# A change to a kernel

A Trainium2 kernel in Tile for eight cores. Each change is traced through the code before it is run; then its result is given, and at the end why.

## The inputs

From the reference program:

~~~python
kernel_name = 'mk_xattn_ffn_d1_seqx_r4_db638b'
~~~

The reference program's inputs, by name, type and shape, before any split over the cores:

~~~text
x: bfloat16 [16, 256, 256]
ctx_1024: bfloat16 [16, 256, 256]
L0_xattn_igate_kernel: bfloat16 [768, 8]
L0_xattn_igate_bias: bfloat16 [8]
L0_xattn_fgate_kernel: bfloat16 [768, 8]
L0_xattn_fgate_bias: bfloat16 [8]
L0_xattn_outnorm_weight: bfloat16 [8, 32]
L0_ffn_w12: bfloat16 [8, 1024, 256]
L0_ffn_w3: bfloat16 [8, 256, 512]
L0_ffn_gate_w: bfloat16 [8, 256]
~~~

## The kernel

This version passes the check below. Parts that the changes do not touch are left out, as marked.

~~~python
import math
from contextlib import ExitStack
import concourse.bass as bass
import concourse.tile as tile
from concourse import mybir
from concourse.libnrt import PhysicalAddress, get_dma_mask_from_physical, logical_to_physical_core_id
BF = mybir.dt.bfloat16
F32 = mybir.dt.float32
U32 = mybir.dt.uint32
I32 = mybir.dt.int32
ALU = mybir.AluOpType
ACT = mybir.ActivationFunctionType
AX = mybir.AxisListType
ENG = mybir.EngineType
GROUPS = [list(range(8))]
MESH = ("core_a", "core_b", "hbm")
C = 64
def input_shard_spec():
    return {
        "x": (MESH, None, None),
        "ctx_1024": (MESH, None, None),
        "L0_ffn_w12": (MESH, None, None),
        "L0_ffn_w3": (MESH, None, None),
    }
WEIGHT = {
    k: w for w, ks in {
        -121.5: "1.1st4",
        -118.0: "1.0st1",
        -117.5: "1.1.xT",
        -110.5: "1.1st1",
        -103.5: "1.hd2",
        -95.0: "0.pp",
        -94.5: "1.hd1",
        -92.0: "0.most",
        -88.0: "1.0sbm",
        -83.0: "1.0st4 1.dd",
        -82.5: "1.0hs",
        -81.5: "1.sc1 1.0.Gw",
        -80.0: "1.1.x1",
        -78.5: "1.1.xln",
        -77.5: "1.sc3",
        -70.0: "1.0.xT",
        -69.0: "1.1.Gw 0.si1",
        -68.0: "1.posm",
        -67.5: "1.Ya2",
        -66.5: "0.0.gtp 1.hd7",
        -64.5: "1.Ya0 1.Yb2",
        -64.0: "1.Yb3 0.tw",
        -61.5: "1.hd5",
        -59.0: "1.sc0",
        -58.0: "1.1hp",
        -55.0: "1.Yb1",
        -54.0: "1.o 0.dd",
        -53.5: "1.pv1",
        -51.0: "1.hd3",
        -50.5: "1.Ya3 1.mxix",
        -49.0: "1.pq1",
        -48.5: "1.0.xln",
        -46.5: "0.si6",
        -45.5: "1.0.x1",
        -43.5: "1.hd0",
        -43.0: "1.hd6 1.pv2",
        -41.5: "1.pq3 1.1hs",
        -41.0: "1.1.n3",
        -40.5: "1.pv3 1.1.hw 0.si0",
        -39.0: "1.pp 1.0.n4",
        -37.0: "0.h10",
        -36.5: "1.0.red",
        -34.5: "0.si7",
        -33.5: "1.1sbm",
        -32.5: "1.0.hw",
        -32.0: "1.1.n4",
        -31.0: "1.0hp 1.0.vr",
# ... lines 74 to 110 left out
        -1.0: "1.ex1 aT1",
        -0.5: "1.y1 1.xg10 1.0.gtp",
        2.0: "1.h13 0.hd1",
        3.5: "0.y0",
# ... lines 115 to 124 left out
        12.0: "0.y1",
        13.0: "1.1.gtp over",
        14.5: "1.rs2_4 1.rh_2 wT2",
        15.5: "1.h15",
# ... lines 129 to 136 left out
        23.0: "1.ga01",
        24.0: "0.1.Gw",
        24.5: "1.1sp",
        25.0: "1.ey0 1.Cm1 0.h05",
        25.5: "1.sps",
        27.0: "0.held 1.ex3",
        27.5: "0.GT 1.pm1",
        29.0: "1.h10",
        30.0: "1.0.sq 1.Cm0",
# ... lines 146 to 152 left out
        37.5: "1.y0",
        39.0: "0.1.gtp",
        39.5: "1.nb",
        40.0: "1.pm0",
# ... lines 157 to 165 left out
        51.0: "1.pm3",
        51.5: "1.GT",
        52.0: "1.ey3",
        52.5: "0.Cm1 1.1.xps",
# ... lines 170 to 209 left out
        113.0: "1.si7",
        113.5: "0.0.Gw",
        115.0: "0.sc3",
        115.5: "0.ex2",
# ... lines 214 to 256 left out
class Plan:
    LAT = {"P": 0.2, "A": 0.13, "D": 0.13, "G": 0.15}
    def __init__(self, banks, free):
        self.banks = {k: [0.0] * n for k, n in banks.items()}
        self.free = dict(free)
        self.ops, self.tiles, self.hints, self.boost = {}, {}, [], {}
    def op(self, name, eng, fn, deps=(), acq=(), uses=(), at=0.0, tail=0.0, every=False):
        assert name not in self.ops, name
        for tag, tile in acq:
            self.tiles[tile] = dict(tag=tag, users=set())
            uses = (*uses, tile)
        self.ops[name] = dict(eng=eng, fn=fn, deps=list(deps), acq=acq, uses=uses, at=at, tail=tail, every=every)
    def run(self):
# ... lines 270 to 280 left out
        def path(n):
            if n not in memo:
                memo[n] = ops[n]["tail"] + min(ops[n]["eng"].values()) + 0.13 + max((path(m) for m in succ[n]), default=0.0)
            return memo[n]
# ... lines 285 to 289 left out
        while todo:
            cand = []
            for n in todo:
# ... lines 293 to 300 left out
                if o["every"]:
                    st = max([t, max(self.free.values()) - 1.0] + [end[d] for d in o["deps"]])
                    best = (st, "D", min(o["eng"].values()))
                for e, dur in () if o["every"] else o["eng"].items():
                    last = [end_ + 0.15 for u in o["uses"] for e_, end_ in self.tiles[u].get("last", {}).items() if e_ != e]
                    st = max([t, *last, self.free[e]] + [end[d] + (self.LAT[eng_of[d]] if eng_of[d] != e else 0.1 * (e != "P")) for d in o["deps"]])
                    if best is None or st + dur < best[0] + best[2]:
                        best = (st, e, dur)
                cand.append((best, n))
            assert cand, todo
            t0 = min(c[0][0] for c in cand)
            (st, e, dur), n = max((c for c in cand if c[0][0] <= t0 + 0.1), key=lambda c: memo[c[1]])
            for (s2, e2, d2), m in cand:
                if e2 == e and memo[m] > memo[n] and s2 < st + 0.5 * dur:
                    (st, e, dur), n = (s2, e2, d2), m
            o = ops[n]
            for tag, tile in o["acq"]:
# ... lines 318 to 321 left out
            if e == "P":
                self.idle(st - self.free[e])
            o["fn"](e, 0.0)
            self.free[e] = end[n] = st + dur
            if o["every"]:
                for k in self.free:
                    self.free[k] = max(self.free[k] + dur, st)
            eng_of[n] = e
            todo.remove(n)
            for u in o["uses"]:
                x = self.tiles[u]
                x["users"].discard(n)
                x.setdefault("last", {})[e] = st + dur
                x["end"] = max(x.get("end", 0.0), st + dur)
                if not x["users"]:
                    self.banks[x["tag"]][x["slot"]] = x["end"] + 0.1
def kernel(tc, ins, outs):
    nc = tc.nc
    V, S, G, T = nc.vector, nc.scalar, nc.gpsimd, nc.tensor
# ... lines 341 to 343 left out
    HL = 0.5 * math.log(32.0)
# ... lines 345 to 352 left out
    ):
        x_sb = cp.tile([128, 4, 256], BF, name="x_sb")
        c_sb = cp.tile([128, 4, 256], BF, name="c_sb")
        wraw = cp.tile([128, 2, 6, 8], BF, name="wraw")
        w12_sb = cp.tile([128, 8, 256], BF, name="w12_sb")
        w3_sb = cp.tile([128, 2, 512], BF, name="w3_sb")
        braw = cp.tile([48, 1], BF, name="braw")
        ow_sb = cp.tile([128, 256], BF, name="ow_sb")
        gw_sb = cp.tile([8, 256], BF, name="gw_sb")
# ... lines 362 to 381 left out
        dif = cp.tile([128, 128], F32, name="dif")
        iotaC = cp.tile([128, C], BF, name="iotaC")
        iota8 = cp.tile([128, 2, 8], F32, name="iota8")
        d16 = cp.tile([128, 16], F32, name="d16")
        ident = cp.tile([128, 128], BF, name="ident")
        identf = cp.tile([128, 128], F32, name="identf")
        neg = cp.tile([128, 4, 128], BF, name="neg")
        tri = cp.tile([128, 128], BF, name="tri")
        cen = cp.tile([128, 128], BF, name="cen")
        bm = cp.tile([128, 4], F32, name="bm")
        zero = cp.tile([128, 1], F32, name="zero")
        ones = cp.tile([128, 1], BF, name="ones")
        most = cp.tile([1, 2], I32, name="most")
        over = cp.tile([1, 1], I32, name="over")
        sel16 = cp.tile([128, 16], F32, name="sel16")
        sel = cp.tile([128, 16, 128], BF, name="sel")
        m2 = cp.tile([128, 256], BF, name="m2")
        wz = cp.tile([128, 2, 6, 48], BF, name="wz")
        bias = cp.tile([48, 1], F32, name="bias")
        v1 = cp.tile([128, 4, 8, 33], BF, name="v1")
        cTm = [cp.tile([128, 4, 2, 256], BF, name=f"cTm{b}") for b in range(2)]
        sb_ = [cp.tile([128, 2, 4, 33], BF, name=f"sb{b}") for b in range(2)]
        st6 = cp.tile([128, 4, 6], F32, name="st6")
        mv = cp.tile([128, 4, 2], F32, name="mv")
        lnv = cp.tile([128, 4], F32, name="lnv")
        rs = cp.tile([128, 4], F32, name="rs")
        q_sb = cp.tile([128, 4, 256], BF, name="q_sb")
        cT = [cp.tile([128, 2, 256], BF, name=f"cT{b}") for b in range(2)]
        qT = [cp.tile([128, 2, 256], BF, name=f"qT{b}") for b in range(2)]
        wT = [cp.tile([128, 1024], BF, name=f"wT{k}") for k in range(3)]
        wall = [cp.tile([128, 8, 1024], BF, name=f"wall{k}") for k in range(3)]
        af = cp.tile([16, 256], F32, name="af")
        mf = cp.tile([16, 256], F32, name="mf")
        ef = cp.tile([16, 256], F32, name="ef")
        lf = cp.tile([16, 256], F32, name="lf")
        cs = cp.tile([16, 256], F32, name="cs")
        av = cp.tile([16, 256], F32, name="av")
        mm = cp.tile([16, 256], F32, name="mm")
        rr = cp.tile([16, 4, 128], F32, name="rr")
        gsb = cp.tile([48, 256], F32, name="gsb")
        aT = cp.tile([128, 2, 16], F32, name="aT")
        wf = cp.tile([128, 4, 16], F32, name="wf")
        gsum = cp.tile([8, 1], F32, name="gsum")
        gwc = cp.tile([8, 256], F32, name="gwc")
        gwT = cp.tile([128, 2, 8], F32, name="gwT")
        o_sb = [cp.tile([128, 2, 256], BF, name=f"o_sb{b}") for b in range(2)]
        oall = [cp.tile([128, 8, 512], BF, name=f"oall{b}") for b in range(2)]
        cc = stack.enter_context(
            tc.collective(replica_groups=GROUPS, shared_outs=[w[:] for w in wall] + [o[:] for o in oall], sems=5)
        )
        def send_weights(k):
            inc = cc.remote_dma_broadcast_einops(wall[k][:], wT[k][:], remote_sem=cc.sems[k], repeat="R p f -> S p R f")
            cc.wait_inc(cc.sems[k], inc, acquire=[wall[k][:]])
        def transp(ps, src, b):
            for dt in range(2):
                for st in range(2):
                    T.transpose(ps[:, dt, 128 * st : 128 * st + 128], src[:, 2 * b + st, 128 * dt : 128 * dt + 128], ident[:])
        def masked_keys(t):
            for b in range(2):
                for k in range(4):
                    rows, cols = slice(32 * k, 32 * k + 32), slice(128 * t, 128 * t + 128)
                    G.tensor_copy(cTm[b][rows, k, :, cols], cT[b][rows, :, cols])
        wm = psM.tile([128, 512], F32, name="rt")[:, 0:128]
        def warm(n):
            for _ in range(int(n)):
                T.matmul(wm, ident[:], ident[:], start=True, stop=True, skip_group_check=True)
        G.iota(dif[:], [[1, 128]], base=0, channel_multiplier=-1, allow_small_or_imprecise_dtypes=True)
        G.iota(d16[:], [[1, 16]], base=0, channel_multiplier=-1, allow_small_or_imprecise_dtypes=True)
# ... lines 450 to 464 left out
        G.memset(cTm[1][:], 0.0)
        V.tensor_scalar(ident[:], dif[:], 0.0, None, ALU.is_equal)
        warm(24)
        V.tensor_scalar(sel16[:], d16[:], 0.0, None, ALU.is_equal)
# ... lines 469 to 477 left out
        S.activation(rs[:], lnv[:], ACT.Exp, scale=-0.5)
        V.tensor_tensor(cen[:], cen[:], ident[:], ALU.add)
        pc = [psA.tile([128, 2, 256], BF, name="pm") for _ in range(2)]
        for b in range(2):
            transp(pc[b], c_sb, b)
        for b in range(2):
            S.copy(cT[b][:], pc[b][:])
        warm(12)
        for i in range(4):
            V.tensor_scalar(q_sb[:, i], x_sb[:, i], mv[:, i, 0:1], rs[:, i : i + 1], ALU.subtract, ALU.mult)
        gp = psM.tile([48, 256], F32, name="yp")
        pq_ = [psB.tile([128, 2, 256], BF, name="pq") for _ in range(2)]
        for b in range(2):
            transp(pq_[b], q_sb, b)
            for k in range(2, 6):
                T.matmul(gp[:], wz[:, b, k], cT[b][:, k % 2], start=(b == 0 and k == 2), stop=False)
        n = 8
        H0 = psH.tile([128, 512], F32, name="H0")
        vp = [H0[:].rearrange("p (i c) -> p i c", i=2), psH.tile([128, 2, 256], F32, name="H1")[:]]
        S.copy(qT[0][:], pq_[0][:])
        V.tensor_copy(qT[1][:], pq_[1][:])
        pw = [psA.tile([128, 1024], BF, name="pm") for _ in range(2)]
        for b in range(2):
            for k in range(2):
                T.matmul(gp[:], wz[:, b, k], qT[b][:, k], start=False, stop=(n == 11))
                n += 1
        for j in range(8):
            T.transpose(pw[0][:, 128 * j : 128 * j + 128], w12_sb[:, j, 0:128], ident[:])
        for j in range(8):
            T.transpose(pw[1][:, 128 * j : 128 * j + 128], w12_sb[:, j, 128:256], ident[:])
        halves = [slice(0, 128), slice(128, 256)]
        V.tensor_copy(bias[:], braw[:])
# ... lines 510 to 515 left out
        for c in halves:
            S.activation(ef[:, c], af[:, c], ACT.Exp, scale=-1.0)
            S.activation(lf[:, c], ef[:, c], ACT.Ln, bias=1.0)
        S.copy(wT[0][:], pw[0][:])
        for i in range(4):
            for dt in range(2):
# ... lines 522 to 526 left out
        pw2 = psM.tile([128, 1024], BF, name="rt")
        for ht in range(4):
            for j in range(2):
                T.transpose(pw2[:, 256 * ht + 128 * j : 256 * ht + 128 * j + 128], w3_sb[:, j, 128 * ht : 128 * ht + 128], ident[:])
        masked_keys(0)
        send_weights(0)
        masked_keys(1)
        def forget(c):
            first = cs[:, 127:128] if c.start else 0.0
            V.tensor_tensor_scan(cs[:, c], mf[:, c], lf[:, c], first, ALU.add, ALU.subtract)
            V.tensor_tensor(av[:, c], gsb[32:48, c], cs[:, c], ALU.subtract)
        def largest(c):
            V.tensor_tensor_scan(mm[:, c], av[:, c], av[:, c], mm[:, 127:128] if c.start else -3.0e38, ALU.max, ALU.max)
        def m2_rows(c):
            V.tensor_copy(m2[0:16, c], mm[:, c])
            V.tensor_tensor(m2[32:48, c], mm[:, c], m2[0:16, c], ALU.subtract)
        forget(halves[0])
        largest(halves[0])
        m2_rows(halves[0])
        for j in range(2):
            S.copy(v1[:, 2 * j : 2 * j + 2, :, 0:32], vp[j].rearrange("p i (h d) -> p i h d", h=8))
        V.tensor_copy(wT[1][:], pw[1][:])
        send_weights(1)
        for b in range(2):
            G.memset(sb_[b][:], 0.0)
        G.iota(iotaC[:], [[1, C]], base=-256, channel_multiplier=0, allow_small_or_imprecise_dtypes=True)
        G.iota(iota8[:, 0], [[1, 8]], base=0, channel_multiplier=0, allow_small_or_imprecise_dtypes=True)
        G.iota(
            iota8[:, 1].rearrange("p (a j) -> p a j", j=2), [[2, 4], [-1, 2]], base=1, channel_multiplier=0,
            allow_small_or_imprecise_dtypes=True,
        )
        tps = psM.tile([128, 512], F32, name="yp")
        wm = tps[:, 384:512]
        gps = tps[:, 96:112].rearrange("p (a e) -> p a e", a=2)
        tps = tps[:, 0:96].rearrange("p (a e) -> p a e", a=6)
        for dt in range(2):
            T.transpose(gps[:, dt], gwc[:, 128 * dt : 128 * dt + 128], identf[0:8, 0:8])
        warm(10)
        T.transpose(tps[:, 0], av[:, 0:128], identf[0:16, 0:16])
        warm(8)
        V.tensor_scalar(aT[:, 0], tps[:, 0], -HL, None, ALU.add)
        V.tensor_copy(gwT[:], gps)
        forget(halves[1])
        largest(halves[1])
        m2_rows(halves[1])
        x1 = cp.tile([128, 4, 256], F32, name="x1")
        xln = cp.tile([128, 4, 256], BF, name="xln")
        names = set()
        def sb(name, shape, dt=F32):
            return cp.tile(shape, dt, name=name)
        def tt(e, *args):
            {"D": V, "G": G}[e].tensor_tensor(*args)
        def copy(e, o_, i_):
            V.tensor_copy(o_, i_) if e == "D" else S.copy(o_, i_)
        plan = Plan(
            banks={"pm": 2, "pq": 2, "H0": 1, "H1": 1, "rt": 1, "yp": 1, "hid": 4, "sl": 4},
            free={"P": 11.95, "A": 11.8, "D": 14.15, "G": 14.96},
        )
        op = plan.op
        ps = {}
        pools = {"pm": psA, "pq": psB, "H0": psH, "H1": psH, "rt": psM, "yp": psM}
        def opens(tag, key, shape, dt=F32):
            if tag == "H0":
                ps[key] = H0[:, 0:264].rearrange("p (h d) -> p h d", h=8) if len(shape) == 3 and shape[1] == 8 else H0[:].rearrange("p (i c) -> p i c", i=2)
                return ps[key]
            ps[key] = pools[tag].tile(shape, dt, name=tag)
            if now["idle"] and tag in ("pm", "pq") and dt == F32:
                fill(ps[key][:, 0] if shape[2] == 128 else ps[key][:, 0].rearrange("p a c -> p (a c)"), now["idle"])
            return ps[key]
        now = {"idle": 0.0}
        def fill(to, t):
            for _ in range(max(1, int(0.8 * t / 0.0667))):
                T.matmul(to, ident[:], ident[:], start=True, stop=True, skip_group_check=True)
        def idle(t):
            now["idle"] = 0.0
            if t <= 0.14 or "0.h03" in ps:
                return
            tag = next((k for k in ("yp", "rt") if plan.banks[k][0] <= plan.free["P"]), None)
            if tag:
                fill(psM.tile([128, 512], F32, name=tag)[:, 0:128], t)
            else:
                now["idle"] = t
        plan.idle = idle
        ps["tps"] = tps
        M0 = mm[:, 127:128]
        plan.tiles["tps"] = dict(tag="yp", users=set(), slot=0)
        plan.tiles["pw2"] = dict(tag="rt", users=set(), slot=0)
        plan.banks["yp"][0] = plan.banks["rt"][0] = math.inf
        op("wT2", {"A": 0.9, "D": 0.6}, lambda e, i: copy(e, wT[2][:], pw2[:]), uses=["pw2"])
        op("send2", {"G": 0.4}, lambda e, i: send_weights(2), ["wT2"])
        def rr_(e, idle):
            V.tensor_scalar(rr[:, 0], av[:, 0:128], M0, HL, ALU.subtract, ALU.subtract)
            V.tensor_scalar(rr[:, 1], mm[:, 128:256], -1.0, M0, ALU.mult, ALU.add)
            V.scalar_tensor_tensor(rr[:, 2:4].rearrange("p a c -> p (a c)"), mm[:], -1.0, cs[:], ALU.mult, ALU.subtract)
        def rrT(e, idle):
            for st in range(4):
                T.transpose(tps[:, 2 + st], rr[:, st], identf[0:16, 0:16])
        op("avT", {"P": 0.05}, lambda e, i: T.transpose(tps[:, 1], av[:, 128:256], identf[0:16, 0:16]), uses=["tps"], at=13.8)
        op("aT1", {"D": 0.08}, lambda e, i: V.tensor_scalar(aT[:, 1], tps[:, 1], -HL, None, ALU.add), ["avT"], uses=["tps"])
        op("rr", {"D": 0.74}, rr_)
        op("rrT", {"P": 0.15}, rrT, ["rr"], uses=["tps"])
        op("wf", {"A": 0.1}, lambda e, i: S.activation(wf[:], tps[:, 2:6], ACT.Exp), ["rrT"], uses=["tps"])
        op("wfm", {"D": 0.09}, lambda e, i: V.tensor_scalar(wf[:, 2:4], wf[:, 2:4], 4e12, None, ALU.min), ["wf"])
        def attention(z):
            q = f"{z}."
            sl = slice(128 * z, 128 * z + 128)
            D = [sb(f"{q}D{g}", [128, 4, 128], BF) for g in range(4)]
            Cm = [sb(f"{q}Cm{g}", [128, 4, 128], BF) for g in range(4)]
            def state(u):
                w = f"{q}{u}"
                hd = slice(8 * u, 8 * u + 8)
                v1s = sb(w + "v1s", [128, 8, 33], BF)
                hs = sb(w + "hs", [128, 8, 33], BF)
                op(
                    w + "st1", {"D": 0.34, "G": 0.6},
                    lambda e, i: tt(e, v1s[:], v1[:, 2 * u], wf[:, 0, hd].unsqueeze(2).to_broadcast([128, 8, 33]), ALU.mult), ["wf"],
                )
                def sp(e, idle):
                    t = opens("yp", w + "sp", [128, 2, 4, 33])
                    for dt in range(2):
                        T.matmul(t[:, dt], c_sb[:, 2 * u, 128 * dt : 128 * dt + 128], v1s[:, 4 * dt : 4 * dt + 4], start=True, stop=True)
                op(w + "sp", {"P": 0.14}, sp, [w + "st1"], acq=[("yp", w + "sp")])
                def sbm(e, idle):
                    if e == "D":
                        V.tensor_tensor(
                            sb_[u][:], ps[w + "sp"][:], bm[:].unsqueeze(1).unsqueeze(3).to_broadcast([128, 2, 4, 33]), ALU.mult
                        )
                        return
                    for k in range(4):
                        S.copy(sb_[u][32 * k : 32 * k + 32, :, k], ps[w + "sp"][32 * k : 32 * k + 32, :, k])
                op(w + "sbm", {"D": 0.34, "A": 0.44}, sbm, [w + "sp"], uses=[w + "sp"])
                def hp(e, idle):
                    t = opens("yp", w + "hp", [128, 8, 33])
                    for dt in range(2):
                        T.matmul(t[:, 4 * dt : 4 * dt + 4], qT[u][:, dt, 128:256], sb_[u][:, dt], start=True, stop=True)
                op(w + "hp", {"P": 0.14}, hp, [w + "sbm"], acq=[("yp", w + "hp")])
                op(
                    w + "hs", {"D": 0.34},
# ... lines 665 to 669 left out
                op(
                    w + "st4", {"P": 0.14},
                    lambda e, i: T.matmul(ps[f"{q}H{u}"][:, :, 0:33], ident[:], hs[:], start=False, stop=True, skip_group_check=True),
                    [w + "hs", f"{q}pv{2 * u + 1}"], uses=[f"{q}H{u}"],
                )
            for g in range(4):
                u, k = g // 2, g % 2
                def pm(e, idle, g=g, u=u, k=k):
                    p = opens("pm", f"{q}pm{g}", [128, 4, 128])
                    for j in range(4):
                        T.matmul(p[:, j], sel[:, 8 * u + 4 * k + j], m2[:, sl], start=(j == 0), stop=False, skip_group_check=True)
                    T.matmul(p[:], ident[:], neg[:], start=False, stop=True, skip_group_check=True)
                def pq(e, idle, g=g, u=u, k=k):
                    p = opens("pq", f"{q}pq{g}", [128, 4, 128])
                    for j in range(4):
                        T.matmul(p[:, j], cTm[u][:, j, k, sl], qT[u][:, k, sl], start=True, stop=True)
                def ex(e, idle, js, g=g, u=u, k=k):
                    for j in js:
                        bh = 8 * u + 4 * k + j
                        S.activation(D[g][:, j], ps[f"{q}pm{g}"][:, j], ACT.Exp, bias=aT[:, z, bh : bh + 1])
                def pv(e, idle, g=g, u=u, k=k):
                    if k == 0:
                        opens(f"H{u}", f"{q}H{u}", [128, 8, 33])
                    for j in range(4):
                        h = 4 * k + j
                        T.matmul(
                            ps[f"{q}H{u}"][:, h, 0:33], Cm[g][:, j], v1[:, 2 * u + z, h],
                            start=(h == 0), stop=(z == 0), skip_group_check=True,
                        )
                op(f"{q}pm{g}", {"P": 0.53}, pm, at=14.35 * z, acq=[("pm", f"{q}pm{g}")])
                op(f"{q}pq{g}", {"P": 0.26}, pq, acq=[("pq", f"{q}pq{g}")])
                if z == 0:
                    op(f"{q}ex{g}", {"A": 1.0}, lambda e, i, ex=ex: ex(e, i, range(4)), [f"{q}pm{g}"], uses=[f"{q}pm{g}"])
                else:
                  op(f"{q}ey{g}", {"A": 0.5}, lambda e, i, ex=ex: ex(e, i, (0, 1)), [f"{q}pm{g}", "aT1"], uses=[f"{q}pm{g}"])
                  op(f"{q}ex{g}", {"A": 0.5}, lambda e, i, ex=ex: ex(e, i, (2, 3)), [f"{q}ey{g}"], uses=[f"{q}pm{g}"])
                op(
                    f"{q}Cm{g}", {"D": 0.6}, lambda e, i, g=g: V.tensor_tensor(Cm[g][:], D[g][:], ps[f"{q}pq{g}"][:], ALU.mult),
                    [f"{q}ex{g}", f"{q}pq{g}"], uses=[f"{q}pq{g}"],
                )
                if k == 0:
# ... lines 711 to 726 left out
                def n1(e, idle, n=n, hk=hk, hd=hd):
                    V.scalar_tensor_tensor(n[:], ps[hk][:, :, 32], -1.0, wf[:, 2 + z, hd], ALU.mult, ALU.max)
# ... lines 729 to 777 left out
        GTAG = ("pq", "pq")
        YTAG = (("yp", "H1"), ("yp", "rt"))
        def router(b):
# ... lines 781 to 788 left out
            tk, tw = sb(q + "tk", [128, 2, 2, 8]), sb(q + "tw", [128, 2, 8], BF)
            Gb, Gw = sb(q + "Gb", [128, 2, 8, C], BF), sb(q + "Gw", [128, 2, 8, C], BF)
            GT = sb(q + "GT", [128, 2, 4, 128], BF)
            for t in range(2):
                r, i = f"{q}{t}.", 2 * t + b
                def xps(e, idle, t=t, i=i):
                    if t == 0:
                        opens("rt", q + "rt", [128, 2, 256])
                    p = ps[q + "rt"]
                    for dt in range(2):
                        T.transpose(p[:, t, 128 * dt : 128 * dt + 128], x1[:, i, 128 * dt : 128 * dt + 128], identf[:])
                def stats(e, idle, t=t, i=i):
                    S.activation(junk[:], x1[:, i], ACT.Copy, scale=1.0 / 256.0, accum_out=mv2[:, t, 0:1])
                    S.activation(junk[:], x1[:, i], ACT.Square, scale=1.0 / 16.0, accum_out=mv2[:, t, 1:2])
# ... lines 803 to 806 left out
                op(
                    r + "xT", {"A": 0.26, "D": 0.33},
                    lambda e, i, t=t: copy(e, xT[:, t].rearrange("p a c -> p (a c)"), ps[q + "rt"][:, t]), [r + "xps"], uses=[q + "rt"],
                )
                op(r + "stats", {"A": 0.83}, stats, [r + "x1"])
            def var(e, idle):
                V.tensor_tensor(ve[:], mv2[:, :, 0], mv2[:, :, 0], ALU.mult)
                V.tensor_tensor(ve[:], mv2[:, :, 1], ve[:], ALU.subtract)
                V.tensor_scalar(ve[:], ve[:], 0.0, 1e-5, ALU.max, ALU.add)
            op(q + "var", {"D": 0.36}, var, [q + "0.stats", q + "1.stats"])
            sc = lambda: ps[q + "rt"][:, 0, 0:32].rearrange("p (a e) -> p a e", a=4)
            def sps(e, idle):
                p = sc()
                for t in range(2):
                    for dt in range(2):
                        T.matmul(p[:, t], xT[:, t, dt], gwT[:, dt], start=(dt == 0), stop=(dt == 1), skip_group_check=True)
            def mxix(e, idle):
                for t in range(2):
                    V.max(mx[:, t], sc()[:, t])
                for t in range(2):
                    V.max_index(ix[:, t], mx[:, t], sc()[:, t])
            op(q + "sps", {"P": 0.93}, sps, [q + "0.xT", q + "1.xT"], uses=[q + "rt"])
            op(q + "mxix", {"D": 0.35}, mxix, [q + "sps"], uses=[q + "rt"])
            def mk1(e, idle):
                V.tensor_tensor(
                    mk[:], iota8[:].unsqueeze(2).to_broadcast([128, 2, 2, 8]),
                    ix[:, :, 0:2].unsqueeze(3).to_broadcast([128, 2, 2, 8]), ALU.is_equal,
                )
                V.tensor_tensor(msk[:], mk[:, :, 0], mk[:, :, 1], ALU.add)
# ... lines 836 to 839 left out
            op(q + "held", {"P": 0.08}, lambda e, i: T.matmul(held(), ones[:], msk[:].rearrange("p a e -> p (a e)"), start=True, stop=True), [q + "pps"], uses=[q + "rt"])
            op(q + "most", {"D": 0.08}, lambda e, i: V.tensor_reduce(most[:, b : b + 1], held(), AX.X, ALU.max), [q + "held", q + "posm"], uses=[q + "rt"])
            op(
                q + "posm", {"D": 0.09},
                lambda e, i: V.scalar_tensor_tensor(posm[:], msk[:], -256.0, pps(), ALU.mult, ALU.add), [q + "pps"], uses=[q + "rt"],
            )
            for t in range(2):
                op(
                    f"{q}{t}.G", {"D": 0.6},
                    lambda e, i, t=t: tt(
                        e, Gb[:, t], iotaC[:].unsqueeze(1).to_broadcast([128, 8, C]),
                        posm[:, t].unsqueeze(2).to_broadcast([128, 8, C]), ALU.is_equal,
                    ),
                    [q + "posm"],
                )
            if b == 0:
                def rs(e, idle):
                    S.activation(ve[:], ve[:], ACT.Ln)
                    S.activation(rs2[:], ve[:], ACT.Exp, scale=-0.5)
                op(q + "rs2", {"A": 0.3}, rs, [q + "var"])
            else:
                rsqrt(q + "rs2", rs2, ve, [128, 2], [q + "var"])
            op(
                q + "nb", {"D": 0.08}, lambda e, i: V.scalar_tensor_tensor(nb[:], mv2[:, :, 0], -1.0, rs2[:], ALU.mult, ALU.mult),
                [q + "rs2"],
            )
            def xl(e, idle, t):
                if e == "D":
                    V.tensor_scalar(xln[:, 2 * t + b], x1[:, 2 * t + b], rs2[:, t : t + 1], nb[:, t : t + 1], ALU.mult, ALU.add)
                else:
                    S.activation(xln[:, 2 * t + b], x1[:, 2 * t + b], ACT.Identity, scale=rs2[:, t : t + 1], bias=nb[:, t : t + 1])
            for t in range(2):
                op(f"{q}{t}.xln", {"A": 0.49, "D": 0.32}, lambda e, i, t=t: xl(e, i, t), [q + "nb"])
            def dd_(e, idle):
                V.tensor_tensor(dd[:], mx[:, :, 1], mx[:, :, 0], ALU.subtract)
                V.tensor_tensor(dd[:], dd[:], rs2[:], ALU.mult)
            def pp_(e, idle):
                V.tensor_scalar(pp[:, :, 0], ee[:], -0.5, 0.5, ALU.mult, ALU.add)
                V.tensor_scalar(pp[:, :, 1], ee[:], 0.5, 0.5, ALU.mult, ALU.add)
            def tw_(e, idle):
                V.tensor_tensor(tk[:], mk[:], pp[:].unsqueeze(3).to_broadcast([128, 2, 2, 8]), ALU.mult)
                V.tensor_tensor(tw[:], tk[:, :, 0], tk[:, :, 1], ALU.add)
            op(q + "dd", {"D": 0.27}, dd_, [q + "rs2", q + "mxix"])
            op(q + "ee", {"A": 0.1}, lambda e, i: S.activation(ee[:], dd[:], ACT.Tanh, scale=0.5), [q + "dd", "tbl"])
            op(q + "pp", {"D": 0.2}, pp_, [q + "ee"])
            op(q + "tw", {"D": 0.32}, tw_, [q + "pp", q + "mk"])
            for t in range(2):
                op(
                    f"{q}{t}.Gw", {"G": 1.0},
                    lambda e, i, t=t: tt(e, Gw[:, t], Gb[:, t], tw[:, t].unsqueeze(2).to_broadcast([128, 8, C]), ALU.mult),
                    [q + "tw", f"{q}{t}.G"],
                )
                def gtp(e, idle, t=t):
                    if t == 0:
                        opens(GTAG[b], q + "gtp", [128, 2, 4, 128], BF)
                    for p in range(4):
                        T.transpose(ps[q + "gtp"][:, t, p], Gw[:, t, 2 * p : 2 * p + 2].rearrange("p e c -> p (e c)"), ident[:])
                if t == 0:
                    op(q + "0.gtp", {"P": 0.26}, gtp, [q + "0.Gw"], acq=[(GTAG[b], q + "gtp")])
                else:
                    op(q + "1.gtp", {"P": 0.26}, gtp, [q + "1.Gw", q + "0.gtp"], uses=[q + "gtp"])
            op(q + "GT", {"A": 0.9, "D": 0.6}, lambda e, i: copy(e, GT[:], ps[q + "gtp"][:]), [q + "1.gtp"], uses=[q + "gtp"])
            return Gb, GT, posm, tw
        def experts(b, Gb, GT, posm, tw):
            q = f"{b}."
            xg = sb(q + "xg", [128, 2, 4, 4, C], BF)
            for st in range(2):
                for dt in range(2):
                    g = f"{q}ga{st}{dt}"
                    tag = "pm" if dt == 0 else "pq"
                    def ga(e, idle, st=st, dt=dt, g=g, tag=tag):
                        p = opens(tag, g, [128, 4, 2, C])
                        T.matmul(p[:], xln[:, 2 * st + b, 128 * dt : 128 * dt + 128], Gb[:, st], start=True, stop=True)
                    def xgc(e, idle, st=st, dt=dt, g=g):
                        copy(e, xg[:, dt, :, 0:4:3] if st == 0 else xg[:, dt, :, 2:0:-1], ps[g][:])
                    op(g, {"P": 0.27}, ga, [f"{q}{st}.xln", f"{q}{st}.G"], acq=[(tag, g)])
                    op(f"{q}xg{st}{dt}", {"A": 0.48, "D": 0.6}, xgc, [g], uses=[g])
            for e_ in range(8):
                p, j = e_ // 2, e_ % 2
                def f1(e, idle, half, e_=e_, p=p, j=j):
                    tag = "pq" if half else "pm"
                    hp = opens(tag, f"{q}h{half}{e_}", [128, 4, 2 * C])
                    for ht in range(4):
                        for dt in range(2):
                            c0 = 512 * half + 128 * ht
                            T.matmul(
                                hp[:, ht], wall[dt][:, e_, c0 : c0 + 128],
                                xg[:, dt, p, 2 * j : 2 * j + 2].rearrange("p a c -> p (a c)"),
                                start=(dt == 0), stop=(dt == 1), skip_group_check=True,
                            )
                def f2(e, idle, e_=e_, p=p, j=j):
                    hid = ring("hid", f"{q}hid{e_}")
                    if j == 0:
                        opens(YTAG[b][p % 2], f"{q}yp{p}", [128, 2, 256])
                    for ht in range(4):
                        T.matmul(
                            ps[f"{q}yp{p}"][:, j], hid[:, ht], wall[2][:, e_, 256 * ht : 256 * ht + 256],
                            start=(ht == 0), stop=(ht == 3), skip_group_check=True,
                        )
                xd = [f"{q}xg{st}{dt}" for st in range(2) for dt in range(2)]
                order = [f"{q}h0{e_ - 1}"] if e_ else ["0.h07"] if b else []
                yorder = [f"{q}y{e_ - 1}"] if e_ else ["0.y7"] if b else []
                horder = [f"{q}hd{e_ - 1}"] if e_ else ["0.hd7"] if b else []
                op(f"{q}h0{e_}", {"P": 0.53}, lambda e, i, f1=f1: f1(e, i, 0), xd + order, acq=[("pm", f"{q}h0{e_}")], at=21.0)
                op(f"{q}h1{e_}", {"P": 0.53}, lambda e, i, f1=f1: f1(e, i, 1), [f"{q}h0{e_}"] + ([f"{q}h1{e_ - 1}"] if e_ else []), acq=[("pq", f"{q}h1{e_}")])
                op(
                    f"{q}si{e_}", {"A": 0.48},
                    lambda e, i, e_=e_: S.activation(ring("sl", f"{q}sl{e_}")[:], ps[f"{q}h0{e_}"][:], ACT.Silu),
                    [f"{q}h0{e_}"] + (["tbl"] if b == 0 and e_ == 0 else []) + ([f"{q}si{e_ - 1}"] if e_ else []),
                    uses=[f"{q}h0{e_}"], acq=[("sl", f"{q}sl{e_}")],
                )
                op(
                    f"{q}hd{e_}", {"D": 0.6},
                    lambda e, i, e_=e_: V.tensor_tensor(
                        ring("hid", f"{q}hid{e_}")[:], ring("sl", f"{q}sl{e_}")[:], ps[f"{q}h1{e_}"][:], ALU.mult
                    ),
                    [f"{q}si{e_}", f"{q}h1{e_}"] + horder, uses=[f"{q}h1{e_}", f"{q}sl{e_}"], acq=[("hid", f"{q}hid{e_}")],
                )
                if j == 0:
                    op(f"{q}y{e_}", {"P": 0.53}, f2, [f"{q}hd{e_}"] + yorder, acq=[(YTAG[b][p % 2], f"{q}yp{p}")], uses=[f"{q}hid{e_}"], at=26.5)
                else:
                    op(f"{q}y{e_}", {"P": 0.53}, f2, [f"{q}hd{e_}", f"{q}y{e_ - 1}"], uses=[f"{q}yp{p}", f"{q}hid{e_}"])
                    Y = sb(f"{q}Y{p}", [128, 2, 256], BF)
                    def sc(e, idle, p=p, Y=Y):
                        if p == 0:
                            opens(f"H{b}", q + "acc", [128, 2, 256])
                        for st in range(2):
                            T.matmul(
                                ps[q + "acc"][:, st], GT[:, st, p], Y[:, st],
                                start=(p == 0 and st == 0), stop=(p == 3), skip_group_check=True,
                            )
                    op(
                        f"{q}Ya{p}", {"A": 0.48, "D": 0.6}, lambda e, i, Y=Y, p=p: copy(e, Y[0:64], ps[f"{q}yp{p}"][0:64]),
                        [f"{q}y{e_}"], uses=[f"{q}yp{p}"],
                    )
                    op(
                        f"{q}Yb{p}", {"A": 0.48, "D": 0.6},
                        lambda e, i, Y=Y, p=p: copy(e, Y[64:128, 1::-1], ps[f"{q}yp{p}"][64:128]), [f"{q}y{e_}"], uses=[f"{q}yp{p}"],
                    )
                    d = [f"{q}Ya{p}", f"{q}Yb{p}", q + "GT"]
                    if p == 0:
                        op(f"{q}sc0", {"P": 0.27}, sc, d, acq=[(f"H{b}", q + "acc")])
                    else:
                        op(f"{q}sc{p}", {"P": 0.27}, sc, d + [f"{q}sc{p - 1}"], uses=[q + "acc"])
            op(
                q + "o", {"D": 0.6},
                lambda e, i: V.tensor_tensor(o_sb[b][:], x1[:, b::2], ps[q + "acc"][:], ALU.add),
                [q + "sc3", "rest"], uses=[q + "acc"],
            )
            op(q + "send", {"G": 0.3}, lambda e, i: send(b), [q + "o"], tail=8.0)
        pid = nc.sync.partition_id()
        def send(b):
            phys = lambda lg, arm: logical_to_physical_core_id(lg, arm.node_id_4, trn_type="TRN2")
            for arm in tc.SwitchCoreId([ENG.Pool], n=256):
                rank = arm.logical % 8
                first = arm.logical - rank
                dst = phys(first, arm)
                pa = PhysicalAddress.from_phys(dst)
                cc.remote_dma(
                    oall[b][:, rank], o_sb[b][:].rearrange("p i d -> p (i d)"),
                    remote_sem=cc.sems[3 + b], pid=pa.pnc, routing_id=pa.rid,
                    dma_engine_mask=get_dma_mask_from_physical(arm.pa.phys, dst),
                )
                if rank == 0:
                    inc = sum(bin(get_dma_mask_from_physical(phys(first + r, arm), dst)).count("1") for r in range(8))
                    cc.wait_inc(cc.sems[3 + b], inc, acquire=[oall[b][:]])
            ov = out[:, :, :].rearrange("(r b) (s p) d -> p r b s d", b=2, p=128)
            with tc.If(pid == 0):
                for r in range(8):
                    nc.sync.dma_start(out=ov[:, r, :, b], in_=oall[b][:, r].rearrange("p (i d) -> p i d", i=2))
        flat = lambda t: t[:].rearrange("p a b c -> p (a b c)")[:, 0 : 32 * C].rearrange("p (t k a c) -> p t k a c", t=2, k=8, a=2)
        F = dict(
            pos=sb("Fpos", [128, 2, 8]), tw=sb("Ftw", [128, 2, 8], BF), GT=sb("FGT", [128, 2, 128], BF), y=sb("Fy", [128, 256], BF),
            Gb=flat(cTm[0]), Gw=flat(cTm[1]), xg=sb("Fxg", [128, 2, 2, C], BF), sl=sb("Fsl", [128, 4, 2 * C], BF), hid=sb("Fhid", [128, 4, 2 * C], BF),
        )
        def rest(e, idle):
            n = nc.values_load(over[0:1, 0:1], engines=[ENG.DVE, ENG.PE, ENG.Activation, ENG.Pool, ENG.SP])
            bank = lambda shape, dt=F32: psM.tile(shape, dt, name="rt")
            with tc.If(n > C):
                for b, (_, _, posm, tw) in enumerate((r0, r1)):
                    G.memset(F["Gb"], 0.0)
                    G.memset(F["Gw"], 0.0)
                    V.tensor_scalar(F["pos"][:], posm[:], -float(C), None, ALU.add)
                    V.tensor_copy(F["tw"][:], tw[:])
                    for j in range(2):
                        V.tensor_scalar(F["pos"][:, 1, j::2], posm[:, 1, 1 - j :: 2], -float(C), None, ALU.add)
                        V.tensor_copy(F["tw"][:, 1, j::2], tw[:, 1, 1 - j :: 2])
                    for t in range(2):
                        V.tensor_tensor(
                            F["Gb"][:, t, :, t], iotaC[:].unsqueeze(1).to_broadcast([128, 8, C]),
                            F["pos"][:, t].unsqueeze(2).to_broadcast([128, 8, C]), ALU.is_equal,
                        )
                        V.tensor_tensor(
                            F["Gw"][:, t, :, t], F["Gb"][:, t, :, t], F["tw"][:, t].unsqueeze(2).to_broadcast([128, 8, C]), ALU.mult
                        )
                    with tc.For_i(0, 8, 1) as k:
# ... lines 1036 to 1045 left out
                        for t in range(2):
                            T.transpose(p[0 : 2 * C, t], F["Gw"][:, t, one].rearrange("p k a c -> p (k a c)"), ident[:])
                        V.tensor_copy(F["GT"][0 : 2 * C], p[0 : 2 * C])
                        for half in range(2):
                            p = bank([128, 4, 2 * C])
                            for ht in range(4):
                                for dt in range(2):
                                    c0 = 512 * half + 128 * ht
                                    T.matmul(
                                        p[:, ht], wall[dt][:, one, c0 : c0 + 128].rearrange("p k c -> p (k c)"),
                                        F["xg"][:, dt].rearrange("p a c -> p (a c)"), start=(dt == 0), stop=(dt == 1), skip_group_check=True,
                                    )
                            if half == 0:
                                S.activation(F["sl"][:], p[:], ACT.Silu)
                            else:
                                V.tensor_tensor(F["hid"][:], F["sl"][:], p[:], ALU.mult)
                        p = bank([128, 256])
                        for ht in range(4):
                            T.matmul(
                                p[0 : 2 * C], F["hid"][:, ht], wall[2][:, one, 256 * ht : 256 * ht + 256].rearrange("p k c -> p (k c)"),
                                start=(ht == 0), stop=(ht == 3),
                            )
                        V.tensor_copy(F["y"][0 : 2 * C], p[0 : 2 * C])
                        p = bank([128, 2, 256])
                        for t in range(2):
                            T.matmul(p[:, t], F["GT"][0 : 2 * C, t], F["y"][0 : 2 * C], start=True, stop=True, skip_group_check=True)
                        V.tensor_tensor(x1[:, b::2], x1[:, b::2], p[:], ALU.add)
        op("over", {"D": 0.08}, lambda e, i: V.tensor_reduce(over[:], most[:], AX.X, ALU.max), ["0.most", "1.most"])
        op(
            "rest", {"D": 0.7}, rest, ["over", "0.GT", "1.GT", "1.0.xln", "1.1.xln", "1.tw", "0.si0"],
            acq=[("rt", "rest")], every=True,
        )
        rings = {nm: [sb(f"{nm}{k}", [128, 4, 2 * C], BF) for k in range(4)] for nm in ("hid", "sl")}
        def ring(tag, tile):
            return rings[tag][plan.tiles[tile]["slot"]]
# ... lines 1081 to 1093 left out
~~~

## The check

Each version is built for the chip and then run in the instruction-level simulator with its race detector on. The run must end, and the outputs must be finite and agree with the reference within bounds. A version can fail by a data race, a semaphore race, a deadlock, NaN or inf, wrong values, a read of memory that it has not written, or a refusal by the build. The simulator fills memory that was never written with NaN and refuses most reads of bytes that still belong to an earlier tile. Tile gives a tile its slot at its first write; tiles of one tag take their slots in the order in which the code first writes them, while other ready work may be reordered; a deadlock over slots is found when the kernel is built.

## Change 1, to the kernel above

~~~diff
--- before.py
+++ after.py
@@ -14,7 +14,7 @@
 ENG = mybir.EngineType
 GROUPS = [list(range(8))]
 MESH = ("core_a", "core_b", "hbm")
-C = 64
+C = 32
 def input_shard_spec():
     return {
         "x": (MESH, None, None),
@@ -893,12 +893,12 @@
                     if t == 0:
                         opens(GTAG[b], q + "gtp", [128, 2, 4, 128], BF)
                     for p in range(4):
-                        T.transpose(ps[q + "gtp"][:, t, p], Gw[:, t, 2 * p : 2 * p + 2].rearrange("p e c -> p (e c)"), ident[:])
+                        T.transpose(ps[q + "gtp"][0:2*C, t, p], Gw[:, t, 2 * p : 2 * p + 2].rearrange("p e c -> p (e c)"), ident[:])
                 if t == 0:
                     op(q + "0.gtp", {"P": 0.26}, gtp, [q + "0.Gw"], acq=[(GTAG[b], q + "gtp")])
                 else:
                     op(q + "1.gtp", {"P": 0.26}, gtp, [q + "1.Gw", q + "0.gtp"], uses=[q + "gtp"])
-            op(q + "GT", {"A": 0.9, "D": 0.6}, lambda e, i: copy(e, GT[:], ps[q + "gtp"][:]), [q + "1.gtp"], uses=[q + "gtp"])
+            op(q + "GT", {"A": 0.9, "D": 0.6}, lambda e, i: copy(e, GT[0:2*C], ps[q + "gtp"][0:2*C]), [q + "1.gtp"], uses=[q + "gtp"])
             return Gb, GT, posm, tw
         def experts(b, Gb, GT, posm, tw):
             q = f"{b}."
@@ -933,7 +933,7 @@
                         opens(YTAG[b][p % 2], f"{q}yp{p}", [128, 2, 256])
                     for ht in range(4):
                         T.matmul(
-                            ps[f"{q}yp{p}"][:, j], hid[:, ht], wall[2][:, e_, 256 * ht : 256 * ht + 256],
+                            ps[f"{q}yp{p}"][0:2*C, j], hid[:, ht], wall[2][:, e_, 256 * ht : 256 * ht + 256],
                             start=(ht == 0), stop=(ht == 3), skip_group_check=True,
                         )
                 xd = [f"{q}xg{st}{dt}" for st in range(2) for dt in range(2)]
@@ -965,16 +965,16 @@
                             opens(f"H{b}", q + "acc", [128, 2, 256])
                         for st in range(2):
                             T.matmul(
-                                ps[q + "acc"][:, st], GT[:, st, p], Y[:, st],
+                                ps[q + "acc"][:, st], GT[0:2*C, st, p], Y[0:2*C, st],
                                 start=(p == 0 and st == 0), stop=(p == 3), skip_group_check=True,
                             )
                     op(
-                        f"{q}Ya{p}", {"A": 0.48, "D": 0.6}, lambda e, i, Y=Y, p=p: copy(e, Y[0:64], ps[f"{q}yp{p}"][0:64]),
+                        f"{q}Ya{p}", {"A": 0.48, "D": 0.6}, lambda e, i, Y=Y, p=p: copy(e, Y[0:C], ps[f"{q}yp{p}"][0:C]),
                         [f"{q}y{e_}"], uses=[f"{q}yp{p}"],
                     )
                     op(
                         f"{q}Yb{p}", {"A": 0.48, "D": 0.6},
-                        lambda e, i, Y=Y, p=p: copy(e, Y[64:128, 1::-1], ps[f"{q}yp{p}"][64:128]), [f"{q}y{e_}"], uses=[f"{q}yp{p}"],
+                        lambda e, i, Y=Y, p=p: copy(e, Y[C:2*C, 1::-1], ps[f"{q}yp{p}"][C:2*C]), [f"{q}y{e_}"], uses=[f"{q}yp{p}"],
                     )
                     d = [f"{q}Ya{p}", f"{q}Yb{p}", q + "GT"]
                     if p == 0:
~~~

### Trace

1. The diff, hunk by hunk.
- `C = 64` becomes 32. It resizes `iotaC`, `Gb`, `Gw`, `xg`, the `hid` and `sl` rings, the `ga` and `h` PSUM views and, in `F`, `Gb`, `Gw`, `xg`, `sl` and `hid`, and lowers the threshold in `tc.If(n > C)`.
- `gtp` transposes into partitions `0:2*C` of its tile.
- `GT` is copied on `0:2*C`.
- `f2` writes `yp` on `0:2*C`.
- `sc` contracts over `0:2*C` of `GT` and `Y`.
- `Ya` and `Yb` copy `0:C` and `C:2*C`.

2. Transpose and `GT`. `Gw[:, t, 2p:2p+2]` is [128, 2, 32], flattened to [128, 64], so the transpose output has 64 partitions, matching `[0:2*C, t, p]`. At p = 0, 1 and 3, for both t, the writes cover `[0:64, 2, 4, 128]`. The copy reads exactly that range. Rows 64 to 127 of `GT` are neither written nor read.

3. Expert chain. `hid[:, ht]` is [128, 64], giving an output [64, 256] that matches `[0:2*C, j]`. `Ya` takes rows 0 to 31 and `Yb` rows 32 to 63, swapping j by `1::-1`. Start partition 32 is a quadrant boundary. `sc` then reads `Y[0:64]`, all written by those two copies, which are both in `d`. Its output is [128, 256], with K = 64 on both operands. For p = 0, `start` is set only for st = 0. By the Trainium skill's PSUM page that clears the bank's bits, so st = 1 overwrites its own clear columns. Nothing unwritten is met here.

4. Gather. `ga` writes [128, 4, 2, 32], 256 fp32 or 1 KiB, from `Gb[:, st]` of 256 columns. `xgc` places st 0 at indices 0 and 3, and st 1 at 2 and 1. The swapped expert order in `iota8[:, 1]` (1, 0, 3, 2, ...) makes indices 0 and 1 the even expert and 2 and 3 the odd one. The pairing does not depend on C. `f1` outputs [128, 64] per ht, and its moving operand is 2 by 32 columns. Shapes agree.

5. Slot values. `iotaC` is now -256 to -225, exact in bf16. `posm` is `msk * -256 + pps`. A chosen token at position 0 to 31 matches; an unchosen token has no negative offset of that size and does not match. Position 32 matches nothing in the main path.

6. Does the overflow path cover the lost tokens? Each block has 128 tokens with two choices over 8 experts, a mean of 32 per expert, so some count above 32 is nearly certain and `tc.If(n > C)` is taken. `F["pos"]` subtracts 32, so it serves positions 32 to 63. Formerly 64 + 64 covered any count up to 128; now positions from 64 up would be dropped silently. For near-even routing the spread is about 5, so 64 lies far out. The input values are not printed, so this is a risk only.

7. Shapes in `rest`. `flat` takes `32*C` = 1024 of the 2048 elements of `cTm`, and 2*8*2*32 = 1024. `F["GT"][0:64]`, `F["y"][0:64]` and `p[0:64]` are already written in terms of `2 * C`. The half tile [128, 4, 64] holds 1 KiB, within a bank. The memsets of `F["Gb"]` and `F["Gw"]` precede the partial writes. Part of the loop is left out and is not judged.

8. Row tiles in `acc`. K drops to 64, and all `sc` matmuls use the same starting row 0, since `GT[0:2*C, st, p]` and `Y[0:2*C, st]` both start at partition 0. The preceding user of H0 or H1 is evacuated before its slot is reused, and the identity fills go elsewhere. No two row tiles run into this bank from the changed code.

9. Is there a consumer of these shapes that still has 64 built in? `opens` contains `if now["idle"] and tag in ("pm", "pq") and dt == F32:` and then `fill(ps[key][:, 0] if shape[2] == 128 else ps[key][:, 0].rearrange("p a c -> p (a c)"), now["idle"])`. Formerly an `h` tile was [128, 4, 128], so `shape[2] == 128` held, and a `ga` tile gave [128, 2, 64], flattened to 128 columns. Both suited `T.matmul(to, ident[:], ident[:])`, which produces 128 columns.
- With C = 32 an `h` tile is [128, 4, 64]. `shape[2]` is 64, the else branch is taken, and `ps[key][:, 0]` has two dimensions, which cannot be rearranged by `p a c`.
- A `ga` tile flattens to 64 columns, while the moving operand `ident[:]` has 128. Output and operand disagree.
Either one stops construction.

10. Is that call reached? `idle` sets `now["idle"] = t` when the gap exceeds 0.14, `"0.h03"` is not yet in `ps`, and neither `yp` nor `rt` is free by `plan.free["P"]`. The candidates are the four `0.ga` ops and the `h` ops before `0.h03`. `rt` is held by a router tile over much of this time. `yp` is taken by `sp` and `hp` of attention 1. Durations are constants, so C does not alter the plan, and the outcome is the same on every build. The schedule depends on left-out lines of `run` and `WEIGHT`, so the hit cannot be computed. The else branch fits only the four-dimensional `ga` tile, the sole F32 one under `pm` or `pq`, which indicates that such a gap was met or expected there.

11. Space and synchronisation. Buffers shrink. No DMA, semaphore or wait is altered; `send` and `o` keep their dependencies, and `o` still waits for `rest`.

12. Weighing. The edited partition ranges are consistent. The earliest possible failure is the fill in `opens`, at construction, before any value is computed. Behind it stands loss of tokens beyond position 63, and the newly exercised `rest`. The forecast is a build refusal through the unadjusted fill shape, with a sizeable chance of a pass if no such gap falls on a `ga` or early `h` tile.

Verdict before the run: the build refuses it (chance of passing: 42 in 100).

### Result

The version was refused by the build.

~~~text
AssertionError: matmul output free dimension mismatch: expected 128 (rhs free dimension), but got 64
~~~

## Trying a fix

Step 9 found it: the expected 128 are the columns of `ident[:]`, and the 64 are the flattened `[2, C]` slice of a `ga` tile. The fill needs 128 columns whatever C is. Flattening the whole tile first also cures the three-dimensional `h` tile.

~~~diff
--- before.py
+++ after.py
@@ -592,5 +592,5 @@
             ps[key] = pools[tag].tile(shape, dt, name=tag)
             if now["idle"] and tag in ("pm", "pq") and dt == F32:
-                fill(ps[key][:, 0] if shape[2] == 128 else ps[key][:, 0].rearrange("p a c -> p (a c)"), now["idle"])
+                fill(ps[key][:].rearrange("p a c -> p (a c)" if len(shape) == 3 else "p a b c -> p (a b c)")[:, 0:128], now["idle"])
             return ps[key]
         now = {"idle": 0.0}
~~~

Attention tiles keep their old 128 columns; `ga` and `h` tiles have 256 columns, so the slice fits inside one bank. The real matmuls start afterwards and overwrite the filled columns. No space or slot changes. The remaining risk is what construction hid: the overflow branch, now likely taken with partly unseen lines, and any token at position 64 or above, which neither path serves. A pass is more likely than not. Chance of passing: 70 in 100.

The patched version passed the check.

The pass confirms that a full 128-column view of the borrowed tile lets construction finish, and that the outputs stay within bounds. The patch cures the fault for the check and keeps both the warm-up fills and the whole change. It does not show that the overflow branch ran, which the forecast called likely with lines left out, nor that positions from 64 up are safe. The patched version was not run on a chip.

## Why change 1 failed

The deciding rule is the build's: outside the FP8 DoubleRow modes, a matmul's output must have as many free columns as its moving operand. The old view followed C while `ident[:]` did not. Before the change, `2 * C` happened to equal the identity's width, in the `ga` view and in the last dimension of an `h` tile alike, and that equality protected both branches of the expression.

On a chip. The build refuses this version, so no program exists and nothing reaches a chip.

The trace in hindsight. Step 9 decided it. Step 10 left open whether such a gap occurs, resting on left-out lines of `run` and `WEIGHT`; the refusal settles that it does.

Step 10 is false in one place: "The candidates are the four `0.ga` ops and the `h` ops before `0.h03`". The guard is `"0.h03" in ps`, and `idle` runs before the op's function, so `0.h03` itself also qualifies, as does any attention `pm` or `pq` op, or `1.ga` op, planned before it. Of these the attention tiles cannot raise the fault, since their last dimension is 128 whatever `C` is. Step 2 also miscounts with "At p = 0, 1 and 3": the loop is `for p in range(4)`, and it takes p = 2 as well to cover `[0:64, 2, 4, 128]`; its conclusion stands.

The second fault of step 9, the `h` tile's pattern, is mended in the patched version, though no run tested it alone. Step 6's limit of 64 positions remains; the pass shows only that with the check's inputs it did not push the outputs out of bounds.

To carry over. When a size constant such as `C` changes, follow every view whose width depends on it, including warm-up matmuls into borrowed PSUM tiles, and compare its columns with the fixed width of the other operand.
